# A change to a kernel

A Trainium2 kernel in raw Bass. Each change is traced through the code before it is run; then its result is given, and at the end why.

## The inputs

From the reference program:

~~~python
kernel_name = 'mk_decoder_postln_d4_seqx_r4_11e1e7'
~~~

The reference program's inputs, by name, type and shape:

~~~text
x: float32 [2, 1024, 256]
ctx_1024: float32 [2, 77, 256]
mask_S2_ik0: int32 [77]
mask_BxS2_bf0: bool [2, 77]
mask_Bx1xSxS2_ik1: int32 [2, 1, 1024, 77]
L0_attn_w_i: float32 [256]
L0_attn_w_f: float32 [256]
L0_attn_w_h: float32 [256]
L0_xattn_qkv_w: float32 [768, 256]
L0_xattn_proj_w: float32 [256, 256]
L0_xattn_proj_b: float32 [256]
L0_ffn_W_exp: float32 [256, 1024]
L0_ffn_b_exp: float32 [1024]
L0_ffn_up_weights: float32 [10, 512, 2, 2]
L0_ffn_up_bias: float32 [1024]
L0_ffn_down_weights: float32 [10, 512, 2, 2]
L0_ffn_W_con: float32 [1024, 256]
L0_ffn_b_con: float32 [256]
L0_ffn_down_bias: float32 [256]
L1_attn_Wq: float32 [256, 256]
L1_attn_bq: float32 [256]
L1_attn_Wk: float32 [256, 256]
L1_attn_bk: float32 [256]
L1_attn_Wv: float32 [256, 256]
L1_attn_bv: float32 [256]
L1_attn_Wo: float32 [256, 256]
L1_attn_bo: float32 [256]
L1_xattn_Wq: float32 [256, 256]
L1_xattn_Wk: float32 [256, 256]
L1_xattn_Wv: float32 [256, 256]
L1_xattn_Wo: float32 [256, 256]
L1_ffn_Wr: float32 [256, 8]
L1_ffn_Wg: float32 [8, 256, 512]
L1_ffn_Wu: float32 [8, 256, 512]
L1_ffn_Wd: float32 [8, 512, 256]
L1_ffn_Sg: float32 [256, 512]
L1_ffn_Su: float32 [256, 512]
L1_ffn_Sd: float32 [512, 256]
L2_attn_Wq: float32 [16, 16]
L2_attn_Wk: float32 [16, 16]
L2_attn_Wv: float32 [16, 16]
L2_attn_W_out: float32 [256, 256]
L2_attn_b_out: float32 [256]
L2_xattn_Wq: float32 [256, 64]
L2_xattn_bq: float32 [64]
L2_xattn_Wk: float32 [256, 64]
L2_xattn_bk: float32 [64]
L2_ffn_gate_W: float32 [256, 8]
L2_ffn_W1: float32 [8, 256, 128]
L2_ffn_b1: float32 [8, 128]
L2_ffn_W2: float32 [8, 128, 256]
L2_ffn_b2: float32 [8, 256]
L2_ffn_Ws1: float32 [256, 128]
L2_ffn_bs1: float32 [128]
L2_ffn_Ws2: float32 [128, 256]
L2_ffn_bs2: float32 [256]
L2_ffn_route_scale: float32 []
L3_attn_Wq: float32 [256, 256]
L3_attn_Wk: float32 [256, 256]
L3_attn_Wv: float32 [256, 256]
L3_attn_Wo: float32 [256, 256]
L3_xattn_Wq: float32 [256, 256]
L3_xattn_Wk: float32 [256, 256]
L3_xattn_Wv: float32 [256, 256]
L3_xattn_Wo: float32 [256, 256]
L3_ffn_router_w: float32 [256, 16]
L3_ffn_router_b: float32 [16]
L3_ffn_w1: float32 [16, 256, 512]
L3_ffn_b1: float32 [16, 512]
L3_ffn_w2: float32 [16, 512, 256]
L3_ffn_b2: float32 [16, 256]
~~~

## The kernel

This version passes the check below. Parts that the changes do not touch are left out, as marked.

~~~python
from contextlib import ExitStack
import concourse.bass as bass
from concourse import mybir
F32 = mybir.dt.float32
F32R = mybir.dt.float32r
BF16 = mybir.dt.bfloat16
I32 = mybir.dt.int32
U8 = mybir.dt.uint8
U32 = mybir.dt.uint32
ALU = mybir.AluOpType
ACT = mybir.ActivationFunctionType
AX = mybir.AxisListType
P = 128
D = 256
KT = D // P
NB = 2
S = 1024
T = NB * S
NT = T // P
CH = 512
NCH = T // CH
M = 77
H = 16
HD = D // H
HU = 4
NU = H // HU
# ... lines 27 to 152 left out
    def copy(eng, to, rows, h, which, rows_of, ready, cols=slice(0, S)):
# ... lines 154 to 167 left out
    def await_copies(eng, half):
        eng.wait_ge(keys_opened[half], copies)
        eng.wait_ge(queries_opened[half], copies)
# ... lines 171 to 200 left out
    def copy(eng, to, rows, h, which, ready, cols=slice(0, S)):
# ... lines 202 to 214 left out
    def await_copies(eng, half):
        if half == 0:
            eng.wait_ge(s.ones_set, 16)
        eng.wait_ge(keys_opened[half], 16 * HU)
        eng.wait_ge(queries_opened[half], 16 * HU)
# ... lines 220 to 222 left out
def row_norm(nc, env, products, rows=None, kept=True, ahead=None, masks=None, route=None, front=None):
    RING = 5 if route or front else 6
    TRING = 2
    LAG = 5
# ... lines 227 to 271 left out
            def turn(t):
                pe.wait_ge(s.normed, t + 1)
                if t >= TRING:
                    pe.wait_ge(s.stored, t - TRING + 1)
                for k in range(KT):
                    mm = pe.transpose(tr_ps[:, t % TRING, k * P:(k + 1) * P], env.x[:, t, k * P:(k + 1) * P], env.ident[:, :])
                mm.then_inc(s.spun, 1)
# ... lines 279 to 383 left out
NS = 10
FOLDS = ("up_low", "up_high", "down_high", "down_low")
def folding(nc, env, st, dram, fold):
    SUB = 32
# ... lines 388 to 394 left out
    spots = sbuf(nc, st, "spots", [P, 2, P // SUB])
# ... lines 396 to 453 left out
    def chain(eng, n):
        high, down = n in (1, 2), n // 2
        y, tmp = small[:, down], part[:, down]
        step, done = (s.d_step, s.down_spread) if down else (s.u_step, s.up_spread)
# ... lines 458 to 477 left out
        to = spread[:, n]
        if high:
            to = to.rearrange("p f (c i) -> p f c i", i=P // SUB)
            a = y.unsqueeze(3).broadcast_to([P, NB8, SUB, P // SUB])
            b = spots[:, 1, :].unsqueeze(1).unsqueeze(1).broadcast_to([P, NB8, SUB, P // SUB])
        else:
            to = to.rearrange("p f (a j) -> p f a j", j=SUB)
# ... lines 485 to 666 left out
def wide_cross(nc, env, dram, loaded):
# ... lines 668 to 673 left out
    with ExitStack() as st:
# ... lines 675 to 688 left out
        with ExitStack() as inner:
# ... lines 690 to 708 left out
            def _(pe):
                def scores(u):
                    if u >= 2:
                        pe.wait_ge(s.sub_done, u - 1)
                    b = u * QT // HT
                    for t in range(QT):
                        tok = (u * QT + t) * P
                        for k in range(KT):
                            mm = pe.matmul(score_ps[:, u % 2, t, 0:M], env.xT[:, k, tok:tok + P], qkT[:, k, b * M:(b + 1) * M],
                                           start=(k == 0), stop=(k == KT - 1), skip_group_check=True)
                    mm.then_inc(s.score_ready, 1)
                def turn(u):
                    pe.wait_ge(s.exp_done, u + 1)
                    if u >= 2:
                        pe.wait_ge(s.turned_kept, u - 1)
                    for t in range(QT):
                        mm = pe.transpose(turn_ps[0:M, u % 2, t, :], pr[:, u, t, :], env.ident[:, :])
                    mm.then_inc(s.turned, 1)
# ... lines 727 to 765 left out
            def _(act):
                def exponent(u):
                    act.wait_ge(s.sub_done, u + 1)
                    act.activation(pr[:, u], sc[:, u % 2], ACT.Exp, scale=scale).then_inc(s.exp_done, 1)
# ... lines 770 to 783 left out
            def _(dve):
                def soften(u):
# ... lines 786 to 788 left out
                    if u >= 2:
                        dve.wait_ge(s.exp_done, u - 1)
                    dve.tensor_tensor(sc[:, u % 2], score_ps[:, u % 2, :, 0:M], last(rowmax[:, u, :], M), ALU.subtract)                       .then_inc(s.sub_done, 1)
                def weigh(u):
                    dve.wait_ge(s.exp_done, u + 1)
                    dve.tensor_reduce(rowsum[:, u, :], pr[:, u], AX.X, ALU.add).then_inc(s.sum_done, 1)
                    dve.wait_ge(s.sum_done, u + 1)
                    dve.reciprocal(inv[:, u, :], rowsum[:, u, :]).then_inc(s.inv_done, 1)
# ... lines 797 to 821 left out
        def proj(pe, t, out, kept):
            b, half, j = t // J // 2, t // J % 2, t % J
            for k in range(KT):
                mm = pe.matmul(out, o[:, b * HT + KT * j + k, half * P:(half + 1) * P], projT[:, k, :], start=(k == 0), stop=False,
                               skip_group_check=True)
            return mm
        row_norm(nc, env, proj, rows=rows, kept=False)
# ... lines 829 to 911 left out
def steps_of(kind, half):
    lo, hi = half * CH, (half + 1) * CH
# ... lines 914 to 921 left out
def self_steps(kind):
# ... lines 923 to 925 left out
    else:
        packs = [(step,) for half in range(S // CH) for step in steps_of(kind, half)]
    return [[(j, lo, hi, sum(h - l for _, l, h in pack[:i])) for i, (j, lo, hi) in enumerate(pack)] for pack in packs]
def self_chunks(kind):
    if kind == "window":
        return [[(t, max(0, t * P - WIN), (t + 1) * P, t % 2 * WINQ) for t in (n, n + 1)] for n in range(0, S // P, 2)]
    out = []
    for half in range(S // CH):
        tiles = range(half * CH // P, (half + 1) * CH // P)
        ends = {t: S if kind == "full" else (t + 1) * P for t in tiles}
        some = [(t, k, min(k + CH, ends[t]), 0) for k in range(0, S, CH) for t in tiles if k < ends[t]]
        out += [[c] for c in sorted(some, key=lambda c: c[1] - c[2])]
    return out
def stacked_attention(nc, env, dram, kind, scale, w_count, front, ahead=None):
    TL = S // P
    HALVES = S // CH
    TH = TL // HALVES
    RING = 3
    SLOTS = 3
    PROBS = 3
    LAG = 2
    steps, chunks = self_steps(kind), self_chunks(kind)
    nS, nC = len(steps), len(chunks)
    units = [(b, u) for b in range(NB) for u in range(NU)]
    N = len(units)
    NS, NC = N * nS, N * nC
    LEAD = 10
    HP = 3 * HD
    COPIES = 3 * HU
    GROUPS = N // 2
    wq, wk, wv = env.w3[:, 0], env.w3[:, 1], env.w3[:, 2]
    biased = "bv" in dram
    half_of = [pack[0][1] // CH for pack in steps]
    opens = [i == 0 or half_of[i] != half_of[i - 1] for i in range(nS)]
    closes = [i == nS - 1 or half_of[i] != half_of[i + 1] for i in range(nS)]
    chunk_half = [chunk[0][0] // TH for chunk in chunks]
    NP = max(k0 // CH for chunk in chunks for _, k0, _, _ in chunk) + 1
    QUART = S // 4
    splits = [(what, k, x) for k in range(GROUPS) for what in ("keys", "queries") for x in range(4)]
    late = 2 if kind == "causal" else 0
    split_at = [nC // 2 + x for x in range(8 - late)]
    values_at = (3, 5, 6, 7) if kind == "causal" else (2, 3, 4, 5)
    def projections_due(c):
        g, i = divmod(c, nC)
        k = g // 2 + 1
        items = []
        if LEAD <= c < LEAD + 8:
            items.append(splits[8 + c - LEAD])
        if 1 < k < GROUPS and g % 2 == 0 and i in split_at:
            items.append(splits[8 * k + split_at.index(i)])
        if 1 < k < GROUPS and g % 2 and 1 <= i <= late:
            items.append(splits[8 * k + 7 - late + i])
        if i in values_at and g % 2 and k < GROUPS:
# ... lines 979 to 987 stand in the diff
        taken[by_dve] += 1
        holders.append((by_dve, taken[by_dve]))
# ... lines 990 to 1001 stand in the diff
    cleaned_by = [0]
    for step in range(NS):
        cleaned_by.append(cleaned_by[-1] + len(masked_sides(step)))
    with ExitStack() as st:
        wo = sbuf(nc, st, "wo", [P, KT, D])
        bo = sbuf(nc, st, "bo", [P, D]) if "bo" in dram else None
        o = sbuf(nc, st, "o", [P, KT, T])
        with ExitStack() as inner:
            parts, bias, bv = front.parts, front.bias, front.bv
            raw = sbuf(nc, inner, "raw", [P, 4, QUART])
            qst = sbuf(nc, inner, "qst", [P, SLOTS - 1, 2, S], F32R)
            kst = sbuf(nc, inner, "kst", [P, SLOTS - 1, 2, S], F32R)
            v = sbuf(nc, inner, "v", [P, 2, TL, H // 2, 2 * HD])
            prob = sbuf(nc, inner, "prob", [P, PROBS, HU, CH])
            cmax = sbuf(nc, inner, "cmax", [P, HU, TL, NP])
            negc = sbuf(nc, inner, "negc", [P, 2, HU, TH])
            crow = sbuf(nc, inner, "crow", [HU * TH, 2, P], F32R)
            byq = sbuf(nc, inner, "byq", [P, CH])
            pair = sbuf(nc, inner, "pair", [P, HALVES, CH])
            inv = sbuf(nc, inner, "inv", [P, CH // (2 * HD)])
            s = sems(nc, "q_cleared k_cleared split stacked0 stacked1 stacked2 wo_loaded ones_ready act_filled act_freed dve_filled dve_freed neg_ready c_loaded0 c_loaded1 s_ready exp_done "
                         "cleaned av_done turned inverted divided evacuated max_cleared")
            st_ps = psum(nc, inner, "st_ps", [P, 2, 2, CH])
            ring = psum(nc, inner, "ring", [P, RING, CH])
            acc = psum(nc, inner, "acc", [P, CH])
            block = inner.enter_context(nc.Block())
            c_loaded = (s.c_loaded0, s.c_loaded1)
            stacked = (s.stacked0, s.stacked1, s.stacked2)
            def stack_of(keys, g):
                slot = g % SLOTS
                return (kst if keys else qst)[:, slot - 1] if slot else front.first[:, 1 - keys]
            def stacks_done(g):
                return stacked[g % SLOTS], 16 * 2 * COPIES * (g // SLOTS + (g % SLOTS > 0))
            def closing(step):
                return 0 <= step < NS and closes[step % nS]
            def spot(key):
                return ring[:, entries[key][0] % RING, :]
            def filled(key):
                return entries[key][1] + 1
            def freed(e):
                by_dve, count = holders[e]
                return (s.dve_freed if by_dve else s.act_freed), count
# ... lines 1044 to 1046 left out
            def _(sp):
                def stack(g):
                    if g >= SLOTS:
                        sp.wait_ge(s.s_ready, 2 * nS * (g - SLOTS + 1))
# ... lines 1051 to 1063 left out
                for g in range(N):
                    if g + 1 < N:
                        stack(g + 1)
                    for half in range(HALVES):
                        n = g * HALVES + half
                        sp.wait_ge(*freed_of(("turn", n)))
                        for p in range(2):
                            sp.dma_start(stack_of(0, g)[HP:P:64, p, half * CH:(half + 1) * CH].bitcast(F32),
                                         crow[2 * TH * p:2 * TH * (p + 1), n % 2, :].bitcast(F32)).then_inc(c_loaded[half], 16)
                sp.wait_ge(s.wo_loaded, 16 * (1 + (bo is not None)))
            @block.gpsimd
            def _(pool):
                def divide(step):
# ... lines 1077 to 1079 left out
                    to = pair[:, half, :].rearrange("p (n r) -> p n r", r=2 * HD)[:, :, u % 2 * HD:(u % 2 + 1) * HD]
# ... lines 1081 to 1083 left out
                    pool.tensor_tensor(to, blocks[:, :, 0:HD], last(inv[:, :], HD), ALU.mult).then_inc(s.divided, 1)
                def split(item):
# ... lines 1086 to 1088 left out
                    hi, lo = (parts[:, which, part, x * QUART:(x + 1) * QUART] for part in range(2))
                    pool.wait_ge(*freed_of(item))
                    pool.tensor_tensor(lo, raw[:, n % 4, :], hi.bitcast(F32), ALU.subtract).then_inc(s.split, 1)
# ... lines 1092 to 1102 left out
                for c in range(LEAD):
                    splits_due(c)
                if bo is not None:
                    pool.wait_ge(s.wo_loaded, 32)
                for step in range(NS + LAG + 1):
                    if closing(step - LAG - 1):
                        divide(step - LAG - 1)
                    if step >= NS:
                        continue
                    for i, (sign, base, c0, c1) in enumerate(masked_sides(step)):
                        if i:
                            pool.wait_ge(s.cleaned, cleaned_by[step] + i)
                        else:
                            pool.wait_ge(s.exp_done, 2 * (step + 1))
                        to = prob[:, step % PROBS, :, c0:c1]
                        pool.affine_select(out=to, in_=to, compare_op=ALU.is_ge, fill=0.0, base=base,
                                           pattern=[[0, HU], [sign, c1 - c0]], channel_multiplier=-sign).then_inc(s.cleaned, 1)
                    if bo is not None and step % nS in (nS // 3, nS // 2):
                        t = 2 * (step // nS) + (step % nS == nS // 2)
                        pool.tensor_tensor(env.x[:, t, :], env.x[:, t, :], bo[:, :], ALU.add)
                    if step + LEAD < NC:
                        splits_due(step + LEAD)
            @block.tensor
            def _(pe):
                def room(key):
                    e = entries[key][0]
                    if e >= RING:
                        pe.wait_ge(*freed(e - RING))
                def project(what, k, x):
                    key = (what, k, x)
                    b, u = units[2 * k]
                    m, tok = u // 2, b * S + x * QUART
                    room(key)
                    w = wk if what == "keys" else wq
                    for kt in range(KT):
                        mm = pe.matmul(spot(key)[:, 0:QUART], w[:, kt, m * P:(m + 1) * P], env.xT[:, kt, tok:tok + QUART], start=(kt == 0),
                                       stop=(kt == KT - 1), skip_group_check=True)
                    mm.then_inc(s.act_filled, 1)
                def project_values(k, x):
                    key = ("values", k, x)
                    b, u = units[2 * k]
                    m = u // 2
                    room(key)
                    for i in range(2):
                        tok = b * S + (x * 2 + i) * P
                        for kt in range(KT):
# ... lines 1149 to 1246 stand in the diff
                    key = (what, k, x)
                    n = splits.index(key) - 8
                    which, m = int(what == "queries"), units[2 * k][1] // 2
                    act.wait_ge(s.act_filled, filled(key))
                    if k and x == 0:
                        if k == 1:
                            for half in range(HALVES):
                                front.await_copies(act, half)
                        else:
                            act.wait_ge(*stacks_done(2 * k - 2))
                        act.wait_ge(*stacks_done(2 * k - 1))
                    if n >= 4:
                        act.wait_ge(s.split, n - 3)
                    bias_of = bias[:, 1 - which, m:m + 1]
                    act.activation(parts[:, which, 0, x * QUART:(x + 1) * QUART], spot(key)[:, 0:QUART], ACT.Identity, bias=bias_of)
                    act.activation(raw[:, n % 4, :], spot(key)[:, 0:QUART], ACT.Identity, bias=bias_of).then_inc(s.act_freed, 1)
                def keep_values(k, x):
                    key = ("values", k, x)
                    act.wait_ge(s.act_filled, filled(key))
                    if k >= 2:
                        act.wait_ge(s.av_done, 2 * nS * (k - 1))
                    act.activation(v[:, k % 2, 2 * x:2 * x + 2, :, 0:HD], spot(key)[:, 0:D].rearrange("p (i h d) -> p i h d", i=2, h=H // 2),
                                   ACT.Copy).then_inc(s.act_freed, 1)
                def extras(c):
                    for what, g, x in projections_due(c):
                        if what != "values":
                            keep(what, g, x)
                        elif not biased:
                            keep_values(g, x)
                if not biased:
                    for x in range(4):
                        keep_values(0, x)
                for c in range(LEAD):
                    extras(c)
                for step in range(NS):
                    n = steps[step % nS][-1]
                    n = n[3] + n[2] - n[1]
                    for p in range(2):
                        if step >= PROBS:
                            act.wait_ge(s.av_done, step - PROBS + 1)
# ... lines 1287 to 1294 stand in the diff
                    g, i = divmod(c, nC)
                    for a in heads:
                        key = ("piece", c, a)
                        dve.wait_ge(s.dve_filled, filled(key))
                        if g:
                            dve.wait_ge(s.neg_ready, (g - 1) * HALVES + chunk_half[i] + 1)
                        t, k0, k1, _ = chunks[i][0]
                        dve.tensor_reduce(cmax[:, a, t:t + 1, k0 // CH], spot(key)[:, 0:k1 - k0], AX.X, ALU.max)\
                           .then_inc(s.dve_freed, 1)
                def keep_values(k, x):
                    key = ("values", k, x)
                    m = units[2 * k][1] // 2
                    dve.wait_ge(s.dve_filled, filled(key))
                    if k >= 2:
                        dve.wait_ge(s.av_done, 2 * nS * (k - 1))
                    dve.tensor_tensor(v[:, k % 2, 2 * x:2 * x + 2, :, 0:HD], spot(key)[:, 0:D].rearrange("p (i h d) -> p i h d", i=2, h=H // 2),
                                      over(bv[:, m * P:(m + 1) * P], 2).rearrange("p i (h d) -> p i h d", h=H // 2), ALU.add)\
                       .then_inc(s.dve_freed, 1)
                def negate(c):
                    n = c // nC * HALVES + chunk_half[c % nC]
                    half = n % HALVES
# ... lines 1316 to 1333 stand in the diff
                    if hc:
                        dve.wait_ge(s.divided, hc)
                    dve.transpose(byq[:, :], acc[:, :]).then_inc(s.turned, 1)
                    dve.wait_ge(s.turned, hc + 1)
                    dve.reciprocal(inv[:, :], byq[:, :].rearrange("p (n r) -> p n r", r=2 * HD)[:, :, HD]).then_inc(s.inverted, 1)
                def put(step):
                    g, half = step // nS, half_of[step % nS]
                    b, u = units[g]
                    if u % 2:
                        dve.wait_ge(s.divided, g * HALVES + half + 1)
                        dve.transpose(o[:, u // 2, b * S + half * CH:b * S + (half + 1) * CH], pair[:, half, :]).then_inc(s.evacuated, 1)
                if biased:
                    dve.wait_ge(front.s.bv_loaded, 16)
                    for x in range(4):
# ... lines 1348 to 1367 stand in the diff
            return mm
        row_norm(nc, env, project, ahead=ahead)
def self_attention(nc, env, dram, kind, scale, w_count, front, ahead=None, masks=None):
    TL = S // P
    HALVES = S // CH
    TH = TL // HALVES
    RING = 3
    SLOTS = 3
    PROBS = 3
    LAG = 2
    steps, chunks = self_steps(kind), self_chunks(kind)
    nS, nC = len(steps), len(chunks)
    units = [(b, u) for b in range(NB) for u in range(NU)]
    N = len(units)
    NS, NC = N * nS, N * nC
    LEAD = nC
    wq, wk, wv = env.w3[:, 0], env.w3[:, 1], env.w3[:, 2]
    biased = "bv" in dram
    half_of = [pack[0][1] // CH for pack in steps]
    opens = [i == 0 or half_of[i] != half_of[i - 1] for i in range(nS)]
    closes = [i == nS - 1 or half_of[i] != half_of[i + 1] for i in range(nS)]
    chunk_half = [chunk[0][0] // TH for chunk in chunks]
    NP = max(k0 // CH for chunk in chunks for _, k0, _, _ in chunk) + 1 if kind != "window" else 1
    QUART = S // 4
    project_at = [nC // 2 + x // 2 * nC // 4 for x in range(8)]
    def part(k0):
        return k0 // CH if kind != "window" else 0
    def projections_due(c):
        g, i = divmod(c, nC)
        items = []
        for x in range(8):
            k = g // 2 + 1
            if k < N // 2 and g % 2 * nC + i == project_at[x]:
                items.append(("keys" if x < 4 else "queries", k, x % 4))
            if g == 2 and i == x * nC // 8 or c == nC // 2 - 1 and x >= 4:
                items.append(("values", g // 2, x))
        return items
    def turns_due(c):
        spots = [c - 1] * (c > 0) + [c] * (c == NC - 1)
        return [i // nC * HALVES + chunk_half[i % nC] for i in spots
                if i % nC == nC - 1 or chunk_half[i % nC] != chunk_half[i % nC + 1]]
    entries, holders, taken = {}, [], [0, 0]
    def enter(key, by_dve):
        entries[key] = (len(holders), taken[by_dve])
        taken[by_dve] += 1
        holders.append((by_dve, taken[by_dve]))
    for x in range(4):
        enter(("values", 0, x), int(biased))
    for c in range(NC):
        for a in (2, 3, 0, 1):
            enter(("piece", c, a), 1)
# ... lines 1419 to 1422 left out
    def masked_sides(step):
        sides = []
        for j, lo, hi, at in steps[step % nS] if kind != "full" else ():
            off, n = lo - j * P, hi - lo
            if off < P:
                sides.append((1, off, at, at + min(n, P - off)))
            if kind == "window" and off + n > WIN:
                skip = max(0, WIN - off)
                sides.append((-1, WIN - 1 - off - skip, at + skip, at + n))
        return sides
    cleaned_by = [0]
    for step in range(NS):
        cleaned_by.append(cleaned_by[-1] + len(masked_sides(step)))
    with ExitStack() as st:
# ... lines 1437 to 1439 left out
        with ExitStack() as inner:
# ... lines 1441 to 1444 left out
            prob = sbuf(nc, inner, "prob", [P, PROBS, HU, CH])
            cmax = sbuf(nc, inner, "cmax", [P, HU, TL, NP])
            negc = sbuf(nc, inner, "negc", [P, 2, HU, TH])
            crow = sbuf(nc, inner, "crow", [HU * TH, 2, P])
            byq = sbuf(nc, inner, "byq", [P, CH])
            pair = sbuf(nc, inner, "pair", [P, HALVES, CH])
            inv = sbuf(nc, inner, "inv", [P, CH // (2 * HD)])
            seen = sbuf(nc, inner, "seen", [P, 2, 2 * WINQ])
            s = sems(nc, "wo_loaded bv_loaded ones_ready act_filled act_freed dve_filled dve_freed neg_ready c_loaded0 c_loaded1 s_ready exp_done seen_max "
# ... lines 1454 to 1456 left out
            acc = psum(nc, inner, "acc", [P, CH])
            block = inner.enter_context(nc.Block())
            c_loaded = (s.c_loaded0, s.c_loaded1)
# ... lines 1460 to 1464 left out
            def stacks_done(g):
                return stacked[g % SLOTS], 16 * 2 * HU * (g // SLOTS + (g % SLOTS > 0))
            def closing(step):
                return 0 <= step < NS and closes[step % nS]
            def spot(key):
                return ring[:, entries[key][0] % RING, :]
            def filled(key):
                return entries[key][1] + 1
# ... lines 1473 to 1478 left out
            def _(sp):
                def stack(g):
                    if g < SLOTS:
                        sp.wait_ge(cleared[g], 2)
                    else:
                        sp.wait_ge(s.s_ready, 2 * nS * (g - SLOTS + 1))
# ... lines 1485 to 1500 left out
                for n in range(N * HALVES):
                    g, half = divmod(n, HALVES)
                    sp.wait_ge(*freed_of(("turn", n)))
                    sp.dma_start(heads_of(0, g)[HD:P:2 * HD, half * CH:(half + 1) * CH], crow[:, n % 2, :]).then_inc(c_loaded[half], 16)
                    if half and g + 2 < N:
                        stack(g + 2)
                sp.wait_ge(s.wo_loaded, 16 * (1 + (bo is not None)))
            @block.gpsimd
            def _(pool):
                def divide(step):
# ... lines 1511 to 1513 left out
                    to = pair[:, half, :].rearrange("p (n r) -> p n r", r=2 * HD)[:, :, u % 2 * HD:(u % 2 + 1) * HD]
# ... lines 1515 to 1517 left out
                    pool.tensor_tensor(to, blocks[:, :, 0:HD], last(inv[:, :], HD), ALU.mult).then_inc(s.divided, 1)
# ... lines 1519 to 1527 left out
                for step in range(NS + LAG + 1):
# ... lines 1529 to 1532 left out
                    for i, (sign, base, c0, c1) in enumerate(masked_sides(step)):
                        if i:
                            pool.wait_ge(s.cleaned, cleaned_by[step] + i)
                        else:
                            pool.wait_ge(s.exp_done, 2 * (step + 1))
                        to = prob[:, step % PROBS, :, c0:c1]
                        pool.affine_select(out=to, in_=to, compare_op=ALU.is_ge, fill=0.0, base=base,
                                           pattern=[[0, HU], [sign, c1 - c0]], channel_multiplier=-sign).then_inc(s.cleaned, 1)
# ... lines 1541 to 1544 left out
            def _(pe):
                def room(key):
                    e = entries[key][0]
                    if e >= RING:
                        pe.wait_ge(*freed(e - RING))
# ... lines 1550 to 1559 left out
                def project_values(b, x):
# ... lines 1561 to 1563 left out
                    for k in range(KT):
                        mm = pe.matmul(spot(key)[:, 0:D], env.xT[:, k, tok:tok + P], wv[:, k, :], start=(k == 0), stop=(k == KT - 1),
                                       skip_group_check=True)
                    mm.then_inc(s.dve_filled if biased else s.act_filled, 1)
                def group(step, p, c):
                    pack = steps[step % nS] if step is not None else []
                    chunk = chunks[c % nC] if c is not None else []
                    if pack:
                        g = step // nS
                        if step:
                            pe.wait_ge(s.exp_done, 2 * (step - 1) + p + 1)
                        if p == 0 and opens[step % nS]:
                            pe.wait_ge(c_loaded[half_of[step % nS]], 16 * (g + 1))
                    if chunk:
                        gm = c // nC
                        if p == 0 and c in (0, nC // 2):
                            front.await_copies(pe, c * 2 // nC)
                        elif p == 0 and c % nC == 0:
                            pe.wait_ge(*stacks_done(gm))
                            if gm == 1:
                                pe.wait_ge(s.ones_set, 16 * (SLOTS - 1))
                        masked = kind == "window" and p == 0 or kind == "causal" and chunk[0][2] == (chunk[0][0] + 1) * P
                    for i in range(max(len(pack), len(chunk))):
                        if i < len(pack):
                            j, lo, hi, at = pack[i]
                            for side in range(2):
# ... lines 1590 to 1593 left out
                                if i == len(pack) - 1 and side:
                                    mm.then_inc(s.s_ready, 1)
                        if i < len(chunk):
                            t, k0, k1, at = chunk[i]
                            for side in range(2):
# ... lines 1599 to 1605 left out
                                if i == len(chunk) - 1 and not masked:
                                    mm.then_inc(s.dve_filled, 1)
                    for side in range(2 if chunk and masked else 0):
                        to = spot(("piece", c, 2 * (1 - p) + side))
                        if kind == "causal":
                            n = chunk[0][2] - chunk[0][1]
                            mm = pe.matmul(to[:, n - P:n], env.identb[:, :], env.causal_qk[:, :], start=False, stop=True,
                                           skip_group_check=True)
# ... lines 1614 to 1616 left out
                        else:
                            pe.matmul(to[:, 0:P], env.identb[:, :], env.window_qk[:, WIN:], start=False, stop=True, skip_group_check=True)
                            mm = pe.matmul(to[:, WINQ:2 * WINQ], env.identb[:, :], env.window_qk[:, :], start=False, stop=True,
                                           skip_group_check=True)
                        mm.then_inc(s.dve_filled, 1)
                def extras(c):
                    for n in turns_due(c):
                        key = ("turn", n)
                        room(key)
                        pe.wait_ge(s.neg_ready, n + 1)
                        pe.transpose(spot(key)[0:HU * TH, 0:P], negc[:, n % 2].rearrange("p a t -> p (a t)"), env.ident[:, :])\
                          .then_inc(s.dve_filled, 1)
                    for what, g, x in projections_due(c):
                        if what == "values":
                            project_values(g, x)
                        else:
                            project(what, g, x)
                def weigh(step):
                    g, i = divmod(step, nS)
                    b, u = units[g]
                    half = half_of[i]
                    hc = g * HALVES + half
                    if masked_sides(step):
                        pe.wait_ge(s.cleaned, cleaned_by[step + 1])
                    else:
                        pe.wait_ge(s.exp_done, 2 * (step + 1))
                    if opens[i]:
                        pe.wait_ge(*freed_of(("values", b, 7 if kind == "full" or half else 3)))
                        if hc:
                            pe.wait_ge(s.turned, hc)
                    for n, (j, lo, hi, at) in enumerate(steps[i]):
                        for a in range(HU):
                            mm = pe.matmul(acc[32 * a:32 * (a + 1), lo - half * CH:hi - half * CH],
                                           v[:, b, j, u * HU + a, :], prob[:, step % PROBS, a, at:at + hi - lo],
                                           start=(opens[i] and n == 0), stop=closes[i], skip_group_check=True)
                    mm.then_inc(s.av_done, 1)
# ... lines 1653 to 1671 left out
            def _(act):
                def keep(what, k, x):
                    key = (what, k, x)
                    act.wait_ge(s.act_filled, filled(key))
                    if what == "keys" and x == 0:
                        if k == 1:
                            for half in range(HALVES):
                                front.await_copies(act, half)
# ... lines 1680 to 1689 left out
                def extras(c):
                    for what, g, x in projections_due(c):
                        if what != "values":
                            keep(what, g, x)
                        elif not biased:
                            keep_values(g, x)
# ... lines 1696 to 1712 left out
            def _(dve):
                def pieces(c, heads):
                    g, i = divmod(c, nC)
                    for a in heads:
                        key = ("piece", c, a)
                        dve.wait_ge(s.dve_filled, filled(key))
                        if g:
                            dve.wait_ge(s.neg_ready, (g - 1) * HALVES + chunk_half[i] + 1)
                        (t, k0, k1, _), final = chunks[i][0], chunks[i][-1]
                        if len(chunks[i]) == 2 and t:
                            dve.tensor_reduce(cmax[:, a, t:t + 2, 0], spot(key)[:, 0:2 * WINQ].rearrange("p (t n) -> p t n", t=2),
                                              AX.X, ALU.max).then_inc(s.dve_freed, 1)
                        else:
                            if len(chunks[i]) == 2:
                                dve.tensor_reduce(cmax[:, a, 1:2, 0], spot(key)[:, WINQ:2 * WINQ], AX.X, ALU.max)
                            dve.tensor_reduce(cmax[:, a, t:t + 1, part(k0)], spot(key)[:, 0:k1 - k0], AX.X, ALU.max)\
                               .then_inc(s.dve_freed, 1)
# ... lines 1730 to 1756 left out
                def negate(c):
                    n = c // nC * HALVES + chunk_half[c % nC]
                    half = n % HALVES
                    dve.wait_ge(s.seen_max, 2 * (c + 1))
                    dve.tensor_reduce(negc[:, n % 2], cmax[:, :, half * TH:(half + 1) * TH, :], AX.X, ALU.max, negate=True)\
                       .then_inc(s.neg_ready, 1)
                def extras(c):
                    if c % nC == nC - 1 or chunk_half[c % nC] != chunk_half[c % nC + 1]:
                        negate(c)
                    for n in turns_due(c):
                        key = ("turn", n)
                        dve.wait_ge(s.dve_filled, filled(key))
                        if n >= 2:
                            dve.wait_ge(c_loaded[n % 2], 16 * (n // 2))
                        dve.tensor_copy(crow[:, n % 2, :], spot(key)[0:HU * TH, 0:P]).then_inc(s.dve_freed, 1)
                    for what, b, x in projections_due(c):
                        if what == "values" and biased:
                            keep_values(b, x)
# ... lines 1775 to 1811 left out
        row_norm(nc, env, project, ahead=ahead, masks=masks)
def cross_attention(nc, env, dram, kind, hd, scale, weights, w_count, mask=None, ahead=None, route=None, split=None, early=None):
    G = HD // hd
    NX = H // G // HU
    VW = 2 * HD
    TL = S // P
    PER = TL + 1
    LEAD = 2
    HALVES = S // CH
    units = [(b, u) for b in range(NB) for u in range(NX)]
    N = len(units)
# ... lines 1823 to 1836 left out
    with ExitStack() as st:
        wo = sbuf(nc, st, "wo", [P, KT, D]) if G == 1 else None
        o = sbuf(nc, st, "o", [P, KT, T])
        with ExitStack() as inner:
# ... lines 1841 to 1845 left out
            prob = sbuf(nc, inner, "prob", [M, 2, HU, CH])
            negc = sbuf(nc, inner, "negc", [P, 2, HU, TL])
            crow = sbuf(nc, inner, "crow", [HU * TL, P])
            byq = sbuf(nc, inner, "byq", [P, CH])
            pair = sbuf(nc, inner, "pair", [P, HALVES, CH])
# ... lines 1851 to 1858 left out
            acc = psum(nc, inner, "acc", [P, CH])
# ... lines 1860 to 1898 left out
            def _(pe):
# ... lines 1900 to 1924 left out
                def piece(g, t):
# ... lines 1926 to 1934 left out
                    masked = kind != "xcausal" or t == 0
# ... lines 1936 to 1942 left out
                def turn(g):
                    e = g * PER + TL
                    pe.wait_ge(s.max_done, e)
                    pe.transpose(max_ps[0:HU * TL, e % 2, 0:P], negc[:, g % 2].rearrange("p a t -> p (a t)"), env.ident[:, :])\
                      .then_inc(s.max_ready, 1)
# ... lines 1948 to 1968 left out
                def weigh(g, h, gg):
                    b, u = units[g]
                    n = (g * HALVES + h) * G + gg
                    pe.wait_ge(s.exp_done, 2 * (g * HALVES + h + 1))
                    if n:
                        pe.wait_ge(s.turned, n)
                    for a in range(HU):
                        mm = pe.matmul(acc[32 * a:32 * a + VW, :], v[:, b, (u * HU + a) * G + gg, :],
                                       prob[:, (g * HALVES + h) % 2, a, :], start=True, stop=True, skip_group_check=True)
                    mm.then_inc(s.av_done, 1)
# ... lines 1979 to 2057 left out
                def turn(g):
                    e = g * PER + TL
                    dve.wait_ge(s.max_ready, e + 1)
                    if g:
                        dve.wait_ge(s.c_loaded, 16 * HU * g)
                    dve.tensor_copy(crow[:, :], max_ps[0:HU * TL, e % 2, 0:P]).then_inc(s.max_done, 1)
# ... lines 2064 to 2116 left out
def expert_split(nc, st, dram, NG, per, F):
    NWE = KT * per * F + per * F // P * D
    hi = sbuf(nc, st, "w_hi", [P, NG, NWE], F32R)
    lo = sbuf(nc, st, "w_lo", [P, NG, NWE], F32R)
# ... lines 2121 to 2137 left out
    return named(hi=hi, lo=lo, NG=NG, per=per, F=F, opened=staticmethod(opened))
# ... lines 2139 to 2334 left out
        front = opening()
        row_norm(nc, env, turned(env, lambda k, t: y[:, k, t * P:(t + 1) * P]), ahead=ahead, front=front)
    return front
def routed_moe(nc, env, dram, E, K, F, glu, shared, out=None, ahead=None, front=None, early=None):
# ... lines 2339 to 2344 left out
    NWE = NW * KT * F + NF * D
# ... lines 2346 to 2351 left out
    PAIR = 2
    NU2 = NT // PAIR
    RU = 8 if glu else 6
# ... lines 2355 to 2361 left out
    spot = {item: n for n, item in enumerate(order)}
# ... lines 2363 to 2411 left out
        room = sbuf(nc, st, "room", [P, RU * PAIR * K * D])
# ... lines 2413 to 2436 left out
        rows, ys = env.rows_dram, env.ys_dram
# ... lines 2438 to 2656 left out
            def turn(j):
                act_e.wait_ge(s.t_ready, j + 1)
                if j >= 2:
                    act_e.wait_ge(s.up_ready, j - 1)
                act_e.activation(xbT[:, j % 2].rearrange("p k n -> p (k n)"), B[:, j % 2, 0:D], ACT.Copy).then_inc(s.t_kept, 1)
# ... lines 2662 to 2863 left out
    def group(prefix):
        return {n[len(prefix):]: a for n, a in d.items() if n.startswith(prefix)}
# ... lines 2866 to 2868 left out
        env = named(
            w_ready=nc.alloc_semaphore("w_ready"), wide=sbuf(nc, st, "wide", [P, d["L1x_W"].shape[1]]), pad_dram=d["pad_mask"],
            pad_qk=sbuf(nc, st, "pad_qk", [P, NB, M], BF16), pad_kq=sbuf(nc, st, "pad_kq", [M, NB, 1]), sel16=sbuf(nc, st, "sel16", [P, HU]), sel8=sbuf(nc, st, "sel8", [P, HU]),
            rows_dram=d["rows_dram"], ys_dram=d["ys_dram"],
            xT=sbuf(nc, st, "xT", [P, KT, T]), x=sbuf(nc, st, "x", [P, NT, D]), ctxT=sbuf(nc, st, "ctxT", [P, KT, NB * M]),
            ident=sbuf(nc, st, "ident", [P, P]), identb=sbuf(nc, st, "identb", [P, P], BF16),
# ... lines 2875 to 2878 left out
        env.w3 = env.wide[:, 0:3 * KT * D].rearrange("p (a k n) -> p a k n", a=3, k=KT)
        env.logits = env.wide[:, 3 * KT * D:3 * KT * D + NT * 16]
# ... lines 2881 to 3021 left out
        rows = 2 * HU * hd
# ... lines 3023 to 3050 left out
    for n, m, sm, rows in (("W1", "W1", "Ws1", False), ("W2", "W2", "Ws2", True)):
# ... lines 3052 to 3078 left out
~~~

## The check

Each version is built for the chip and then run in the instruction-level simulator with its race detector on. The run must end, and the outputs must be finite and agree with the reference within bounds. A version can fail by a data race, a semaphore race, a deadlock, NaN or inf, wrong values, a read of memory that it has not written, or a refusal by the build. The simulator fills memory that was never written with NaN and refuses most reads of bytes that still belong to an earlier tile.

## Change 1, to the kernel above

~~~diff
--- before.py
+++ after.py
@@ -979,9 +979,9 @@
             items.append(("values", (g + 1) // 2, values_at.index(i)))
         return items
     def turns_due(c):
-        spots = [c - 1] * (c > 0) + [c] * (c == NC - 1)
-        return [i // nC * HALVES + chunk_half[i % nC] for i in spots
-                if i % nC == nC - 1 or chunk_half[i % nC] != chunk_half[i % nC + 1]]
+        i = c - 1
+        ends = c and (i % nC == nC - 1 or chunk_half[i % nC] != chunk_half[i % nC + 1])
+        return [i // nC * HALVES + chunk_half[i % nC]] if ends else []
     entries, holders, taken = {}, [], [0, 0]
     def enter(key, by_dve):
         entries[key] = (len(holders), taken[by_dve])
@@ -990,12 +990,15 @@
     for x in range(4):
         enter(("values", 0, x), int(biased))
     for c in range(NC):
-        for a in (2, 3, 0, 1):
+        for a in (2, 3):
             enter(("piece", c, a), 1)
         for n in turns_due(c):
             enter(("turn", n), 1)
         for item in projections_due(c):
             enter(item, int(item[0] == "values" and biased))
+        for a in (0, 1):
+            enter(("piece", c, a), 1)
+    enter(("turn", N * HALVES - 1), 1)
     def masked_sides(step):
         j, lo, hi, _ = steps[step % nS][0]
         return [(1, 0, 0, P)] if kind == "causal" and lo == j * P else []
@@ -1149,98 +1152,93 @@
                             mm = pe.matmul(spot(key)[:, i * P:(i + 1) * P], env.xT[:, kt, tok:tok + P], wv[:, kt, m * P:(m + 1) * P],
                                            start=(i == 0 and kt == 0), stop=(kt == KT - 1), skip_group_check=True)
                     mm.then_inc(s.dve_filled if biased else s.act_filled, 1)
-                def group(step, p, c):
-                    pack = steps[step % nS] if step is not None else []
-                    chunk = chunks[c % nC] if c is not None else []
-                    if pack:
-                        g = step // nS
-                        if step:
-                            pe.wait_ge(s.exp_done, 2 * (step - 1) + p + 1)
-                        if p == 0 and opens[step % nS]:
-                            pe.wait_ge(c_loaded[half_of[step % nS]], 32 * (g + 1))
-                    if chunk:
-                        gm = c // nC
-                        if p == 0 and c in (0, TH):
-                            front.await_copies(pe, c // TH)
-                        elif p == 0 and c % nC == 0:
-                            pe.wait_ge(*stacks_done(gm))
-                        t, k0, k1, _ = chunk[0]
-                        masked = kind == "causal" and k1 == (t + 1) * P
-                    for side in range(2 if pack else 0):
-                        j, lo, hi, _ = pack[0]
+                def scores(step, p):
+                    g = step // nS
+                    if step:
+                        pe.wait_ge(s.exp_done, 2 * (step - 1) + p + 1)
+                    if p == 0 and opens[step % nS]:
+                        pe.wait_ge(c_loaded[half_of[step % nS]], 32 * (g + 1))
+                    j, lo, hi, _ = steps[step % nS][0]
+                    for side in range(2):
                         rows = slice(64 * side, 64 * (side + 1))
                         mm = pe.matmul(st_ps[:, p, side, 0:hi - lo], stack_of(1, g)[rows, p, j * P:(j + 1) * P], stack_of(0, g)[rows, p, lo:hi],
                                        start=True, stop=True, skip_group_check=True)
-                        if side:
-                            mm.then_inc(s.s_ready, 1)
-                    for side in range(2 if chunk else 0):
-                        key = ("piece", c, 2 * (1 - p) + side)
+                    mm.then_inc(s.s_ready, 1)
+                def pieces(c, pair):
+                    gm = c // nC
+                    if pair == 1 and c in (0, TH):
+                        front.await_copies(pe, c // TH)
+                    elif pair == 1 and c % nC == 0:
+                        pe.wait_ge(*stacks_done(gm))
+                    t, k0, k1, _ = chunks[c % nC][0]
+                    masked = kind == "causal" and k1 == (t + 1) * P
+                    for side in range(2):
+                        key = ("piece", c, 2 * pair + side)
                         room(key)
                         rows = slice(64 * side, 64 * side + HP)
-                        mm = pe.matmul(spot(key)[:, 0:k1 - k0], stack_of(0, gm)[rows, 1 - p, t * P:(t + 1) * P],
-                                       stack_of(1, gm)[rows, 1 - p, k0:k1], start=True, stop=(not masked), skip_group_check=True)
+                        mm = pe.matmul(spot(key)[:, 0:k1 - k0], stack_of(0, gm)[rows, pair, t * P:(t + 1) * P],
+                                       stack_of(1, gm)[rows, pair, k0:k1], start=True, stop=(not masked), skip_group_check=True)
                         if not masked:
                             mm.then_inc(s.dve_filled, 1)
-                    for side in range(2 if chunk and masked else 0):
-                        to = spot(("piece", c, 2 * (1 - p) + side))
+                    for side in range(2 if masked else 0):
+                        to = spot(("piece", c, 2 * pair + side))
                         pe.matmul(to[:, k1 - k0 - P:k1 - k0], env.identb[:, :], env.causal_qk[:, :], start=False, stop=True,
                                   skip_group_check=True).then_inc(s.dve_filled, 1)
+                def turn(n):
+                    key = ("turn", n)
+                    room(key)
+                    pe.wait_ge(s.neg_ready, n + 1)
+                    pe.transpose(spot(key)[0:HU * TH, 0:P], negc[:, n % 2].rearrange("p a t -> p (a t)"), env.ident[:, :])\
+                      .then_inc(s.dve_filled, 1)
                 def extras(c):
                     for n in turns_due(c):
-                        key = ("turn", n)
-                        room(key)
-                        pe.wait_ge(s.neg_ready, n + 1)
-                        pe.transpose(spot(key)[0:HU * TH, 0:P], negc[:, n % 2].rearrange("p a t -> p (a t)"), env.ident[:, :])\
-                          .then_inc(s.dve_filled, 1)
+                        turn(n)
                     for what, g, x in projections_due(c):
                         if what == "values":
                             project_values(g, x)
                         else:
                             project(what, g, x)
-                def weigh(step, later):
+                def weigh(step):
                     g, i = divmod(step, nS)
                     half = half_of[i]
                     hc = g * HALVES + half
                     j, lo, hi, _ = steps[i][0]
-                    n = hi - lo
-                    mid = n // 2 if n == CH else n
-                    c0, c1 = (mid, n) if later else (0, mid)
-                    if not later:
-                        if masked_sides(step):
-                            pe.wait_ge(s.cleaned, cleaned_by[step + 1])
-                        else:
-                            pe.wait_ge(s.exp_done, 2 * (step + 1))
-                    if opens[i] and not later:
+                    if masked_sides(step):
+                        pe.wait_ge(s.cleaned, cleaned_by[step + 1])
+                    else:
+                        pe.wait_ge(s.exp_done, 2 * (step + 1))
+                    if opens[i]:
                         pe.wait_ge(*freed_of(("values", g // 2, 3 if kind == "full" or half else 1)))
                         if hc:
                             pe.wait_ge(s.turned, hc)
-                    for a in range(HU if c1 > c0 else 0):
-                        mm = pe.matmul(acc[32 * a:32 * (a + 1), lo - half * CH + c0:lo - half * CH + c1],
-                                       v[:, g // 2 % 2, j, units[g][1] % 2 * HU + a, :], prob[:, step % PROBS, a, c0:c1],
-                                       start=(opens[i] and not later), stop=closes[i], skip_group_check=True)
-                        if a == HU - 1 and c1 == n:
-                            mm.then_inc(s.av_done, 1)
+                    for a in range(HU):
+                        mm = pe.matmul(acc[32 * a:32 * (a + 1), lo - half * CH:hi - half * CH],
+                                       v[:, g // 2 % 2, j, units[g][1] % 2 * HU + a, :], prob[:, step % PROBS, a, 0:hi - lo],
+                                       start=opens[i], stop=closes[i], skip_group_check=True)
+                    mm.then_inc(s.av_done, 1)
                 pe.wait_ge(env.w_ready, w_count)
                 for x in range(4):
                     project_values(0, x)
                 for c in range(LEAD):
-                    for p in range(2):
-                        group(None, p, c)
+                    pieces(c, 1)
                     extras(c)
+                    pieces(c, 0)
                 pe.wait_ge(s.ones_ready, 2)
                 for step in range(NS):
-                    c = step + LEAD if step + LEAD < NC else None
-                    group(step, 0, c)
+                    c = step + LEAD
+                    scores(step, 0)
+                    if c < NC:
+                        pieces(c, 1)
                     if step >= LAG:
-                        weigh(step - LAG, False)
-                    group(step, 1, c)
-                    if step >= LAG:
-                        weigh(step - LAG, True)
-                    if c is not None:
+                        weigh(step - LAG)
+                    if c < NC:
                         extras(c)
+                        pieces(c, 0)
+                    scores(step, 1)
+                    if c == NC - 1:
+                        turn(N * HALVES - 1)
                 for step in range(NS - LAG, NS):
-                    weigh(step, False)
-                    weigh(step, True)
+                    weigh(step)
             @block.scalar
             def _(act):
                 def keep(what, k, x):
@@ -1287,8 +1285,8 @@
                         act.wait_ge(s.s_ready, 2 * step + p + 1)
                         act.activation(prob[:, step % PROBS, 2 * p:2 * p + 2, 0:n], st_ps[:, p, :, 0:n], ACT.Exp, scale=scale)\
                            .then_inc(s.exp_done, 1)
-                    if step + LEAD < NC:
-                        extras(step + LEAD)
+                        if p == 0 and step + LEAD < NC:
+                            extras(step + LEAD)
             @block.vector
             def _(dve):
                 def pieces(c, heads):
@@ -1316,18 +1314,22 @@
                     dve.wait_ge(*freed_of(("piece", c, 1)))
                     dve.tensor_reduce(negc[:, n % 2], cmax[:, :, half * TH:(half + 1) * TH, :], AX.X, ALU.max, negate=True)\
                        .then_inc(s.neg_ready, 1)
+                def turn(n):
+                    key = ("turn", n)
+                    dve.wait_ge(s.dve_filled, filled(key))
+                    if n >= 2:
+                        dve.wait_ge(c_loaded[n % 2], 32 * (n // 2))
+                    dve.tensor_copy(crow[:, n % 2, :], spot(key)[0:HU * TH, 0:P]).then_inc(s.dve_freed, 1)
                 def extras(c):
-                    if c % nC == nC - 1 or chunk_half[c % nC] != chunk_half[c % nC + 1]:
-                        negate(c)
                     for n in turns_due(c):
-                        key = ("turn", n)
-                        dve.wait_ge(s.dve_filled, filled(key))
-                        if n >= 2:
-                            dve.wait_ge(c_loaded[n % 2], 32 * (n // 2))
-                        dve.tensor_copy(crow[:, n % 2, :], spot(key)[0:HU * TH, 0:P]).then_inc(s.dve_freed, 1)
+                        turn(n)
                     for what, b, x in projections_due(c):
                         if what == "values" and biased:
                             keep_values(b, x)
+                def closing_pieces(c):
+                    pieces(c, (0, 1))
+                    if c % nC == nC - 1 or chunk_half[c % nC] != chunk_half[c % nC + 1]:
+                        negate(c)
                 def turned(step):
                     hc = step // nS * HALVES + half_of[step % nS]
                     dve.wait_ge(s.av_done, step + 1)
@@ -1348,20 +1350,22 @@
                         keep_values(0, x)
                 dve.wait_ge(s.max_cleared, 1)
                 for c in range(LEAD):
-                    pieces(c, (2, 3, 0, 1))
+                    pieces(c, (2, 3))
                     extras(c)
+                    closing_pieces(c)
                 for step in range(NS + LAG + 3):
                     c = step + LEAD if step + LEAD < NC else None
                     if c is not None:
                         pieces(c, (2, 3))
+                        extras(c)
                     if closing(step - LAG - 2):
                         put(step - LAG - 2)
                     if closing(step - LAG):
                         turned(step - LAG)
                     if c is not None:
-                        pieces(c, (0, 1))
-                    if c is not None:
-                        extras(c)
+                        closing_pieces(c)
+                    if c == NC - 1:
+                        turn(N * HALVES - 1)
         def project(pe, t, out, kept):
             for g in range(KT):
                 mm = pe.matmul(out, o[:, g, t * P:(t + 1) * P], wo[:, g, :], start=(g == 0), stop=(g == KT - 1), skip_group_check=True)
~~~

### Trace

1. The hunks, in order.
- `turns_due`: only the chunk before `c` can now yield a turn; the `c == NC - 1` case leaves.
- `enter` loop: ring order per chunk becomes pieces 2, 3, turn, projections, pieces 0, 1, with one final turn entered last. It touches the slots of `ring` (3 banks) and the counts of `dve_filled`, `act_filled`, `dve_freed`, `act_freed`.
- PE: `group` becomes `scores` and `pieces`; `turn` is split out; `weigh` loses its `later` halves; `scores(step, 1)` moves to the end of the step.
- ACT: `extras` moves between the two exponentials.
- DVE: `turn` is split out, `negate` moves into `closing_pieces`, and `extras` moves ahead of `put` and `turned`.

2. Sizes. S=1024 and CH=512 give HALVES=2, TH=4, N=8. Causal chunks: 4 in half 0 and 8 in half 1, nC=12, NC=96. Full: nC=16, NC=128. `steps_of` is left out; the scores and weighing below assume one step per key tile and half, so nS equals nC.

3. `turns_due`. For c=0, `ends = c and ...` is 0, giving `[]`. Causal c=4: i=3, `chunk_half` goes 0 to 1, so turn 0. c=12: i=11, so turn 1. c=95: i=94, neither clause holds, so `[]`. Turn 15 comes only from `enter(("turn", N * HALVES - 1), 1)`. There is no duplicate key, and turns 0 to 15 are all entered.

4. Does each engine follow the ring order? PE runs `pieces(c, 1)` (keys 2, 3), `extras(c)` (turns, projections), `pieces(c, 0)` (keys 0, 1), and at c=NC-1 `turn(15)`. DVE runs `pieces(c, (2, 3))`, `extras(c)` (turns, then biased values), `closing_pieces(c)`, then `turn(15)`. ACT takes only projections, in order. The LEAD loops have the same shape. Thus `filled(key)` and `freed(e)` count what is really issued, masked pairs included: side 0 then side 1 increment.

5. Slots by hand. With one ACT projection X at chunk c, the order is (c-1,0), (c-1,1), (c,2), (c,3), X, (c,0), (c,1). X waits for (c-1,1), (c,0) for (c,2), (c,1) for (c,3), and the next (c+1,2) for X. With a turn and X, (c,0) waits for (c,3). Every reuse of a bank passes `room`, so PE never writes a bank still being read.

6. Could ACT's `extras` between exponentials lock? At step s, ACT does exp(s,0), keep for c=s+10, exp(s,1). exp(s,0) needs `scores(s, 0)`, first in PE's step, and `av_done` s-2, from weigh(s-3) in PE's step s-1. The keep needs `act_filled`, raised in PE's `extras(c)`, before `scores(s, 1)`. PE reaches `extras` through `weigh(s-2)`, which needs `exp_done` 2(s-1) or `cleaned`, both from step s-2. `scores(s, 0)` needs exp(s-1,0). No edge points forward.

7. The keep's other waits. `s.split` n-3 asks for item n-4, due at least four chunks earlier, on Pool's step s-4 or before. `stacks_done(2k-1)` for k=2, causal: c=30, step 20. SP issues `stack(3)` at g=2, after turn 3 (c=24) and `s_ready` 24, which is twelve steps. Both precede step 20. For full: c=40, step 30, turn 3 at c=32, `s_ready` 32. Satisfied. For k=1, c=10, `stack(1)` is the first act of SP's loop over `g`, behind waits that are left out.

8. DVE's moved `extras`: can it wait on something DVE itself must do later in the step? PE's `extras(c)` lies after `weigh(s-2)`. When that step opens a half, `pe.wait_ge(s.turned, hc)` needs turned(s-3), executed in DVE's iteration s-1. Then turned(s-2) waits for `av_done` s-1, from weigh(s-2), issued before PE's `pieces(c, 0)`. The put of s-4 needs Pool's divide(s-4), at Pool's iteration s-1, behind exponentials and splits of s-2 at latest. All are earlier.

9. The turn chain. `negate(c)` follows `pieces(c, (0, 1))` and waits `freed_of(("piece", c, 1))`, so `cmax` is written. PE's `turn(n)` waits `neg_ready` n+1 in `extras(c+1)`, after `pieces(c+1, 1)`. Those pieces' DVE work does not need the turn. Overwriting `negc[:, n % 2]` for n+2 comes after DVE's own wait on `filled(("turn", n))`, so PE's read has ended. `crow` is guarded by `c_loaded[n % 2], 32 * (n // 2)`, the full increment of both DMAs, which the Trainium skill's DMA page requires before data counts as landed.

10. Is each turn early enough for its scores? Causal half 1 of unit 0: turn 1 at c=12 is step 2; `scores(4, 0)` needs it. Full: turn 1 at c=16 is step 6; needed at step 8. Final turn, causal: c=95 is step 85, unit 7 step 1; needed at step 4 of that unit. Full: step 117, unit 7 step 5; needed at 8. `turn(15)` on PE waits `neg_ready` 16, whose DVE pieces were filled before it. DVE's copy waits `c_loaded[1]` 224, from turns 1 to 13. It holds.

11. `weigh` in one piece. The output is `lo - half*CH : hi - half*CH`, at most 512 fp32, one bank of `acc`. Formerly the second half ran with start False on bits cleared by the first; now one matmul with `start=opens[i]` clears and overwrites. The four heads sit in partitions 32a, four quadrants, and the Trainium skill's PSUM page clears per bank and quadrant, so heads do not disturb one another. `av_done` gets exactly one increment per step, on the last matmul; PE matmuls complete in order.

12. Prob and v reuse. exp(s) overwrites slot s%3 after `av_done` s-2, which is weigh(s-3), the last reader. Values k=2 causal: c=39, step 29, need `av_done` 24; weigh(27) precedes PE's `extras` there. Full: c=50, step 40, need 32; likewise met. DVE, if biased, makes the same wait.

13. `scores` and `st_ps`. p=1 of step s waits `exp_done` 2(s-1)+2, so the banks are drained; the c_loaded wait at p=0 comes first on the same queue. `pieces(c, 1)` keeps `await_copies` at c=0 and 4 and `stacks_done(gm)`, and `pieces(c, 0)` follows it. The two row tiles of a pair write different banks, as the skill demands. The name `pair` inside PE's `pieces` shadows the tile only locally.

14. Weighing. No wait was lost, counts agree with the new order, and no cycle was found. The riskiest new access is PE's write of piece (c,0) into a ring bank soon after `extras`; `pe.wait_ge(*freed(e - RING))` under the re-entered order closes it. What remains is the left-out lines (`freed_of`, `stack`, `splits_due`, `steps_of`). The forecast is a pass.

Verdict before the run: it passes the check (chance of passing: 88 in 100).

### Result

The version passed the check. It also gave the right result on a Trainium2 chip.

## Why change 1 passed

A near version deadlocked:

~~~text
DeadlockException: Deadlock detected!
simulate(): machine quiescent with 36 timeline(s) still parked — deadlock:
  core 0 I-2723: parked on SemWait { wait: SyncWait { sync_type: semaphore, id: 140, ant_name: Some("split_249"), wait_mode: sem_ge_imm, wait_value: Some(8), wait_reg: None }, receive_overhead_ns: 0 }
  core 0 I-2964: parked on SemWait { wait: SyncWait { sync_type: semaphore, id: 147, ant_name: Some("act_freed_256"), wait_mode: sem_ge_imm, wait_value: Some(6), wait_reg: None }, receive_overhead_ns: 35 }
[cut]
~~~

From that version to this one:

~~~diff
--- before.py
+++ after.py
@@ -1286,6 +1286,6 @@
                         act.activation(prob[:, step % PROBS, 2 * p:2 * p + 2, 0:n], st_ps[:, p, :, 0:n], ACT.Exp, scale=scale)\
                            .then_inc(s.exp_done, 1)
-                    if step + LEAD < NC:
-                        extras(step + LEAD)
+                        if p == 0 and step + LEAD < NC:
+                            extras(step + LEAD)
             @block.vector
             def _(dve):
~~~

The riskiest place is a chunk with two ring items between piece pairs, the first of them ACT's. In the causal case, c=15 (step 5) is due the query projection with x=1 for k=1, and values item x=0. The slot order is then (15,2), (15,3), projection, values, (15,0), (15,1). With `RING = 3`, the room wait of (15,1) needs ACT's release of that projection, and PE issues `scores(step, 1)` only afterwards.

This version is safe because `if p == 0 and step + LEAD < NC:` makes ACT keep the projection between its two exponentials. Of what PE issues in this step after `scores(step, 0)`, the keep needs only `extras(c)`, which comes before (15,1); its `s.split` wait, for 2, is met by the items due at c=10 and c=11.

The near version runs `extras` after both exponentials. ACT's second one then waits for `s_ready` from `scores(5, 1)`, PE waits in (15,1) for ACT's release, and that release stands behind the exponential: a closed cycle. With biased values (kept by DVE), the projection is the sixth ACT item, which fits `act_freed_256` at 6. That instruction is likely PE's room wait or Pool's wait for the same item, since the message names no engine. `split_249` at 8 is likely SP waiting for all eight k=1 splits, a consequence; SP's lines are left out. The rule comes from the code's own waits.

The trace in hindsight. The forecast was right. Steps 6 and 7 decided it: within the step the keep needs only `scores(s, 0)` and PE's `extras(c)`, and its other waits are on earlier steps, so ACT can perform it before exp(s,1).

It never drew the reverse edge. Step 5 ran one projection, and a turn with one projection, where (c,0) and (c,1) wait only for DVE's items. It left out two projections at c=15 and c=17, where (c,1) waits for ACT's release. Step 14's "the re-entered order closes it" therefore rests on ACT's placement as well.

The result settles the doubts about `freed_of`, `stack`, `splits_due` and `steps_of` for the tested case. Steps 2, 7 and 8 leaned on those unseen lines.

To carry over. When a change reorders entries of a shared slot ring, run every kind of chunk with the most entries, and for each slot wait check that the releasing engine does not first need something the waiting engine issues later.
